# A change to a kernel

A Trainium2 kernel in raw Bass. Each change is traced through the code before it is run; then its result is given, and at the end why.

## The inputs

From the reference program:

~~~python
kernel_name = 'mk_seq_preln_d1_jaxref_r8_d3a063'
~~~

The reference program's inputs, by name, type and shape:

~~~text
L0_attn_hidden_states: float32 [16, 256, 128]
L0_attn_attn_norm_w: float32 [128]
L0_attn_Wq: float32 [128, 64]
L0_attn_Wk: float32 [128, 64]
L0_attn_Wv: float32 [128, 128]
L0_attn_Wg: float32 [128, 128]
L0_attn_Wgk1: float32 [128, 16]
L0_attn_Wgk2: float32 [16, 64]
L0_attn_bgk2: float32 [64]
L0_attn_gnorm_w: float32 [32]
L0_attn_Wo: float32 [128, 128]
L0_attn_mlp_norm_w: float32 [128]
L0_attn_W_gate: float32 [128, 352]
L0_attn_W_up: float32 [128, 352]
L0_attn_W_down: float32 [352, 128]
L0_ffn_ew: float32 [6, 3]
L0_ffn_act_w: float32 [6]
L0_ffn_We: float32 [20, 128, 128]
L0_ffn_be: float32 [20, 128]
L0_ffn_Wq: float32 [6, 128, 128]
L0_ffn_Wk: float32 [6, 128, 128]
L0_ffn_Wv: float32 [6, 128, 128]
L0_ffn_Wo: float32 [6, 128, 128]
L0_ffn_ln_g: float32 [128]
L0_ffn_ln_b: float32 [128]
~~~

## The kernel

This version passes the check below. Parts that the changes do not touch are left out, as marked.

~~~python
from contextlib import ExitStack
import numpy as np
import concourse.bass as bass
from concourse import mybir
ALU = mybir.AluOpType
ACT = mybir.ActivationFunctionType
AX_X = mybir.AxisListType.X
F32 = mybir.dt.float32
F32R = mybir.dt.float32r
BF16 = mybir.dt.bfloat16
U32 = mybir.dt.uint32
P = 128
D = 128
BATCH, T = 16, 256
TILES = BATCH * T // P
LN_EPS, RMS_EPS, FFN_LN_EPS = 1e-5, 1e-6, 1e-6
# ... lines 17 to 27 left out
NODES, MAX_PREV, EDGES = 6, 5, 20
H, DH = 8, 16
PAIRS = H // 2
KT = T // P
LIVE = 8
GROUPS = BATCH // LIVE
STEPS = NODES * LIVE * GROUPS
VW = 32
GCOL = 4
JH = H // 2
HALF = P // 2
PARTS = 3
KROWS = PARTS * DH
# ... lines 41 to 50 stand in the diff
    for c in range(NODES):
        n = min(c + 1, MAX_PREV)
        s = c - n
        out.append(dict(e=(at + n - 1, at, at + n // 2), src=(c - 1, s, s + n // 2)))
        at += n
    return out
GRAPH = graph()
# ... lines 58 to 62 left out
        self.sem, self.place, self.events = sem, place, events
    def at(self, n):
        return n * self.events + self.place
C_ID, C_CUM, C_MASK, C_MEAN, C_HEAD, C_STATE, C_SIGN, C_END = 0, 128, 256, 768, 896, 900, 1028, 1029
# ... lines 67 to 79 left out
def build(nc, a, consts, out):
    ds = bass.ds
    with ExitStack() as ctx:
# ... lines 83 to 86 left out
        bank = [ctx.enter_context(nc.psum_tensor(f"bank{n}", [P, 512], F32)) for n in range(8)]
# ... lines 88 to 90 left out
        ident = cst[:, C_ID:C_ID + P]
# ... lines 92 to 97 left out
        xall = sb("xall", [P, TILES, D])
# ... lines 99 to 109 left out
        w_fold = sb("w_fold", [P, NODES, 3, D])
        w_out = sb("w_out", [P, NODES, D])
        bcol = sb("bcol", [P, NODES, 3])
        nb5 = sb("nb5", [P, D])
        lng = sb("lng", [P, 2, D])
# ... lines 115 to 118 left out
        st = [sb(f"st{r}", [P, JH, 2 * T], F32R) for r in range(STACKS)]
        hl = [sb(f"hl{n}", [P, 4, T], F32R) for n in range(2)]
        qk = [sb(f"qk{n}", [P, 2, T])[:, :, :] for n in range(2)]
        mxp = [sb(f"mxp{n}", [P, KT, 2, MROW, JH], BF16) for n in range(2)]
        mrows = [sb(f"mrows{n}", [MCOLS, T], BF16) for n in range(2)]
# ... lines 124 to 130 stand in the diff
            def carve(*dims, rows=P):
                n = int(np.prod(dims))
                v = region[0:rows, at[0]:at[0] + n]
                at[0] += n
                assert at[0] <= UW, at[0]
                if len(dims) == 2:
                    v = v.rearrange("p (a b) -> p a b", a=dims[0])
                elif len(dims) == 3:
                    v = v.rearrange("p (a b c) -> p a b c", a=dims[0], b=dims[1])
                return v
            return carve, at
        carve, used = carver()
# ... lines 143 to 185 left out
        carve, used = carver()
# ... lines 187 to 189 left out
        wgk1T = carve(P, rows=RANK)
        wgk2 = carve(QK, rows=RANK)
        wqk = carve(2, NODES, D)
        assert used[0] <= until
        wqkv_raw = xT[:, 0:3 * NODES * D].rearrange("p (j n) -> p j n", j=3)
        wo_raw = xT[:, 18 * D:24 * D].rearrange("p (c n) -> p c n", c=NODES)
        weT = xT[:, 24 * D:30 * D].rearrange("p (b n) -> p b n", b=2)
# ... lines 197 to 213 stand in the diff
        node = carve(LIVE, NODES - 1, T)
        def names(text):
            return {n: sem(n) for n in text.split()}
        def chain(name, events):
            one, events = sem(name), events.split()
            return {e: Event(one, k + 1, len(events)) for k, e in enumerate(events)}
        L = names("x_first x_half x_in const_in wa_in gk_in wo_in mlp_in cols_in nodew_in scal_in ln_in")
        S = names("wa_ok we_t we_c fold_ps fold_ok be_t be_c "
                  "bias_w am0 eps_ok one_ok ones_ok heads_ok prep_d")
        A = names("xn_ok h_ok hT_ps hT_ok z_ps b_ps eb_ok qkp_ps qke_ok qbd_ok "
                  "v_ps v_ok g_ps eg_ok sg_ok keT_ps keT_ok kv_ps am_ok "
# ... lines 225 to 235 stand in the diff
        A.update(chain("heads", "sq_ok ms_ps msl_ok rstd_ok u_ok at_ps x2_ok ss_ok"))
        S.update(chain("gk", "gk1_t gk1_c gk_ps"))
        S.update(chain("bias", "bias_ps bias_c bo_ps bo_ok bias_f nb_b nb_ps"))
        B.update(chain("ctx", "raw_ok rawT_ps rec_ok ctxc_ok ctxT_ps ctxT_ok node_ps"))
# ... lines 240 to 243 left out
        out_d = out.rearrange("b t d -> (b t) d").rearrange("(n t p) d -> n p t d", t=KT, p=P)
        def col(v):
            return v.rearrange("(d a) -> d a", a=1)
        def slots(eng, body, prepare={}):
# ... lines 248 to 253 left out
            for n in range(ITERS - 1, ITERS + 2):
                body(*(m if m < ITERS else None for m in (n + 1, n, n - 1, n - 2)))
        class Step:
            def __init__(self, n):
                self.n = n
                self.c, self.lb = n % (NODES * LIVE) // LIVE, n % LIVE
                self.f = n // (NODES * LIVE) * LIVE + self.lb
                self.last = self.c == NODES - 1
            def nodes(self):
                whole, rest = divmod(self.n, NODES * LIVE)
                return whole * (NODES - 1) * LIVE + min(rest + 1, (NODES - 1) * LIVE)
            def uses(self, ring):
                return self.n // ring + 1
# ... lines 267 to 287 stand in the diff
            at = (bb * 2 + c // 2) * D
# ... lines 289 to 310 stand in the diff
            eng.tensor_tensor(frt[:, 0, :], frt[:, 0, :], fr, ALU.mult).then_inc(B["frd"].sem, 1)
# ... lines 312 to 329 stand in the diff
            sp.dma_start(cst[:, :], consts).then_inc(L["const_in"], 16)
            sp.dma_start(xall[:, 0:TPI, :], x_d[:, 0:TPI, :]).then_inc(L["x_first"], 16)
            sp.dma_start(cols[:, 0:1], col(a["L0_attn_attn_norm_w"])).then_inc(L["cols_in"], 16)
            sp.dma_start(cols[:, 1:2], col(a["L0_attn_mlp_norm_w"])).then_inc(L["cols_in"], 16)
            for h in range(GH):
                sp.dma_start(cols[DV * h:DV * h + DV, 2:3], col(a["L0_attn_gnorm_w"])).then_inc(L["cols_in"], 16)
            sp.dma_start(wa[:, 0:QK], a["L0_attn_Wq"]).then_inc(L["wa_in"], 16)
            sp.dma_start(wa[:, QK:2 * QK], a["L0_attn_Wk"]).then_inc(L["wa_in"], 16)
            sp.dma_start(wa[:, 2 * QK:2 * QK + D], a["L0_attn_Wv"]).then_inc(L["wa_in"], 16)
            sp.dma_start(wa[:, 2 * QK + D:], a["L0_attn_Wg"]).then_inc(L["wa_in"], 16)
            sp.dma_start(wo[:, :], a["L0_attn_Wo"]).then_inc(L["wo_in"], 16)
            sp.dma_start(wgu[:, 0, :], a["L0_attn_W_gate"]).then_inc(L["mlp_in"], 16)
            sp.dma_start(wgu[:, 1, :], a["L0_attn_W_up"]).then_inc(L["mlp_in"], 16)
            sp.dma_start(wd[:, 0:2, :], a["L0_attn_W_down"][0:256, :].rearrange("(m p) d -> p m d", p=P)).then_inc(L["mlp_in"], 16)
            sp.dma_start(wd[0:MROWS[2], 2, :], a["L0_attn_W_down"][256:MLP, :]).then_inc(L["mlp_in"], 16)
            sp.dma_start(xall[:, TPI:TILES // 2, :], x_d[:, TPI:TILES // 2, :]).then_inc(L["x_half"], 16)
            sp.dma_start(be_rows, a["L0_ffn_be"]).then_inc(L["nodew_in"], 16)
            sp.dma_start(we_raw, a["L0_ffn_We"].rearrange("e d n -> d e n")).then_inc(L["nodew_in"], 16)
# ... lines 348 to 350 left out
            sp.dma_start(wo_raw, a["L0_ffn_Wo"].rearrange("c d n -> d c n")).then_inc(L["nodew_in"], 16)
            sp.dma_start(xall[:, TILES // 2:, :], x_d[:, TILES // 2:, :]).then_inc(L["x_in"], 16)
            def stack(a):
                r, old = a.n % STACKS, at_slot(a.n, STACKS)
                if old is not None:
                    sp.wait_ge(B["x_ps"], old.n * UNITS + UNITS)
                for blk, (k, q) in enumerate(((K_HI, Q_HI), (K_HI, Q_LO), (K_LO, Q_HI))):
                    if blk == 0:
                        sp.wait_ge(B["hi_ok"], a.n + 1)
                    if blk == 1:
                        sp.wait_ge(B["lo_ok"], a.n + 1)
                    for s in range(2):
                        to = HALF * s + DH * blk
                        sp.dma_start(st[r][to:to + DH, :, :].bitcast(F32),
                                     hl[a.n % 2][HALF * s:HALF * s + HALF, k:q + 1:q - k, :].bitcast(F32))\
                            .then_inc(stacked[r], 16)
            def maxima_rows(m):
                old = at_slot(m.n, 2)
                if old is not None:
                    sp.wait_ge(B["x_ps"], old.n * UNITS + UNITS)
                else:
                    sp.wait_ge(S["ones_ok"], m.n + 1)
                sp.wait_ge(B["mt_ok"], m.n + 1)
# ... lines 374 to 386 stand in the diff
        def _(pool):
            pool.dma_start(scal[:, 0:18], a["L0_ffn_ew"].rearrange("a b -> (a b)").partition_broadcast(P)).then_inc(L["scal_in"], 16)
            pool.dma_start(scal[:, 18:24], a["L0_ffn_act_w"].partition_broadcast(P)).then_inc(L["scal_in"], 16)
            pool.dma_start(lng[:, 0, :], a["L0_ffn_ln_g"].partition_broadcast(P)).then_inc(L["ln_in"], 16)
            pool.dma_start(lng[:, 1, :], a["L0_ffn_ln_b"].partition_broadcast(P)).then_inc(L["ln_in"], 16)
# ... lines 392 to 394 left out
            for n in range(2):
                pool.memset(mst[n][:, :, :], 0.0).then_inc(S["ones_ok"], 1)
            pool.memset(ones[:, :], 1.0).then_inc(S["ones_ok"], 1)
            pool.wait_ge(L["const_in"], 16)
            pool.tensor_copy(identb[:, :], ident).then_inc(S["ones_ok"], 1)
            def first(f, i, k, j):
# ... lines 401 to 404 left out
                if i is not None:
# ... lines 406 to 408 left out
                    pool.tensor_tensor(xn, hh, xs.unsqueeze(2).to_broadcast([P, TPI, D]), ALU.mult).then_inc(A["xn_ok"], 1)
                if k is not None:
                    pool.wait_ge(A["rstd2_ok"].sem, A["rstd2_ok"].at(k))
                    pool.tensor_tensor(nn, x2, rr2.unsqueeze(2).to_broadcast([P, TPI, D]), ALU.mult).then_inc(A["n_ok"], 1)
                if k is not None:
                    tiles = xall[:, ds(TPI * k, TPI), :]
                    pool.tensor_tensor(tiles, x2, tiles, ALU.add).then_inc(A["res_ok"], 1)
            def split(a):
                to = hl[a.n % 2]
                old = at_slot(a.n, 2)
                if old is not None:
                    pool.wait_ge(stacked[old.n % STACKS], 96 * old.uses(STACKS))
                pool.wait_ge(B["qk_ok"], a.n + 1)
# ... lines 422 to 426 left out
            def split_maxima(m):
                old = at_slot(m.n, 2)
                if old is not None:
                    pool.wait_ge(B["mt_ps"], old.n + 1)
                pool.wait_ge(B["max_ok"], m.n * UNITS + UNITS)
# ... lines 432 to 437 left out
                pool.tensor_tensor(rest, flat, hi, ALU.subtract).then_inc(B["mrest_ok"], 1)
# ... lines 439 to 441 left out
                pool.tensor_tensor(low, rest, mid, ALU.subtract).then_inc(B["mlo_ok"], 1)
# ... lines 443 to 451 left out
            pool.wait_ge(A["xT_ok"], ITERS)
            for n in range(VALS):
# ... lines 454 to 473 stand in the diff
        @block.scalar
        def _(act):
# ... lines 476 to 479 left out
            act.activation(wgk1T, bank[6][0:RANK, 0:P], ACT.Copy).then_inc(S["gk1_c"].sem, 1)
            act.preload_act_table_set(LOGS)
            def first(f, i, k, j):
                if i is not None:
# ... lines 484 to 488 left out
                    act.activation(keT, bank[2][:, 0:TPI * QK].rearrange("p (t k) -> p t k", t=TPI), ACT.Copy).then_inc(A["keT_ok"], 1)
# ... lines 490 to 502 left out
                if i is not None:
                    act.wait_ge(A["g_ps"], i + 1)
                    act.activation(sg, bank[0][:, :], ACT.Tanh, scale=0.5).then_inc(A["eg_ok"], 1)
                if j is not None:
                    gate_tanh(j, 2)
                if k is not None:
# ... lines 509 to 511 left out
                    act.activation(nT, bank[5][:, :], ACT.Copy).then_inc(A["nT_ok"], 1)
                if f is not None:
                    act.wait_ge(A["hT_ps"], f + 1)
                    act.activation(hT, bank[5][:, :], ACT.Copy).then_inc(A["hT_ok"], 1)
                act.preload_act_table_set(LOGS)
                if f is not None:
                    act.wait_ge(A["za_ok"].sem, A["za_ok"].at(f))
                    act.activation(za, za, ACT.Exp).then_inc(A["e_ok"].sem, 1)
                    act.wait_ge(A["e_ok"].sem, A["e_ok"].at(f))
                    act.activation(za, za, ACT.Ln, bias=1.0).then_inc(A["l_ok"].sem, 1)
                if i is not None:
                    act.wait_ge(A["o_ps"].sem, A["o_ps"].at(i))
                    act.activation(osb, bank[0][:, :], ACT.Copy).then_inc(A["o_ok"].sem, 1)
# ... lines 525 to 528 left out
                if i is not None:
                    act.wait_ge(S["eps_ok"], 1)
                    act.wait_ge(A["ms_ps"].sem, A["ms_ps"].at(i))
                    act.activation(sq, bank[5][:, :], ACT.Ln, bias=eps_col[:, 0:1]).then_inc(A["msl_ok"].sem, 1)
                    act.wait_ge(A["msl_ok"].sem, A["msl_ok"].at(i))
                    act.activation(sq, sq, ACT.Exp, scale=-0.5).then_inc(A["rstd_ok"].sem, 1)
                if f is not None:
                    act.wait_ge(A["b_ps"], f + 1)
                    act.activation(eb, bank[1][:, :], ACT.Exp, scale=sign_col).then_inc(A["eb_ok"], 1)
                    act.wait_ge(A["v_ps"], f + 1)
                    act.activation(vsb, quads(4), ACT.Copy).then_inc(A["v_ok"], 1)
                if j is not None:
                    copy_xT(j)
            def inverse_root(v, r, n, ready, log, done, sems=A, scale=1.0):
                act.wait_ge(sems[ready].sem, sems[ready].at(n))
                act.activation(r, v, ACT.Ln, scale=scale).then_inc(sems[log].sem, 1)
                act.wait_ge(sems[log].sem, sems[log].at(n))
                act.activation(r, r, ACT.Exp, scale=-0.5).then_inc(sems[done].sem, 1)
            def copy_qk(a):
                act.wait_ge(B["qk_ps"], a.n + 1)
# ... lines 549 to 556 stand in the diff
            def gate_tanh(j, m):
                act.wait_ge(A["gate_ps"], j * MT + m + 1)
                if m == 2:
                    act.wait_ge(A["hid_ok"], j * MT + m - 1)
                act.activation(eg[0:MROWS[m], m % 2, :], bank[mlp_bank(m)][0:MROWS[m], :], ACT.Tanh, scale=0.5).then_inc(A["eg2_ok"], 1)
            def transposed_weights():
                act.wait_ge(S["be_t"], 1)
                act.activation(beT, bank[5][:, 0:EDGES], ACT.Copy).then_inc(S["be_c"], 1)
                for c in range(NODES):
                    act.wait_ge(S["we_t"], c + 1)
# ... lines 567 to 613 stand in the diff
        @block.vector
        def _(dve):
            def scale_q(c):
                return scal[:, 3 * c:3 * c + 1]
            def first(f, i, k, j):
# ... lines 619 to 626 left out
                if k is not None:
# ... lines 628 to 631 left out
                    dve.tensor_tensor(x2, quads(5), xn, ALU.add).then_inc(A["x2_ok"].sem, 1)
                if f is not None:
# ... lines 634 to 645 left out
                    dve.tensor_scalar(ve[:, 1, :], mv[:, 1, :], 1.0 + RMS_EPS, RMS_EPS * LN_EPS, ALU.mult, ALU.add).then_inc(A["ve_ok"].sem, 1)
                if k is not None:
                    dve.wait_ge(A["ss_ok"].sem, A["ss_ok"].at(k))
                    dve.tensor_scalar(ve2, ss, 1.0 / D, RMS_EPS, ALU.mult, ALU.add).then_inc(A["ve2_ok"].sem, 1)
# ... lines 650 to 733 left out
            def add_mlp(j):
                dve.wait_ge(A["y_ps"], j + 1)
                dve.wait_ge(A["res_ok"], j + 1)
                tiles = xall[:, ds(TPI * j, TPI), :]
# ... lines 738 to 764 left out
            def scores(i, t):
                dve.wait_ge(S["am0"], 1)
                dve.wait_ge(a_ps[t], i + 1)
                dve.copy_predicated(am[:, t, :], causal, bank[[4, 2][t % 2]][:, :]).then_inc(A["am_ok"], 1)
# ... lines 769 to 775 left out
            def scale_weights():
# ... lines 777 to 786 left out
                for c in range(NODES):
                    dve.wait_ge(S["fold_ps"], c + 1)
                    src = bank[3 + c % 2]
# ... lines 790 to 806 left out
            def node_biases():
                dve.wait_ge(S["bo_ps"].sem, S["bo_ps"].at(0))
                dve.tensor_tensor(bcol[:, :, 2:3], bank[7][:, 0:NODES].unsqueeze(2), scal[:, 18:24].unsqueeze(2), ALU.mult)\
# ... lines 810 to 812 left out
                dve.tensor_tensor(bcol[:, :, 2:3], bcol[:, :, 2:3], bprod[:, :, 3:4], ALU.add).then_inc(S["bias_f"].sem, 1)
                dve.wait_ge(S["bias_f"].sem, S["bias_f"].at(0))
                dve.tensor_copy(nb5w, bcol[:, NODES - 1, 2:3].to_broadcast([P, D])).then_inc(S["nb_b"].sem, 1)
# ... lines 816 to 822 stand in the diff
                    old = at_slot(s.n, 2)
# ... lines 824 to 845 stand in the diff
                dve.wait_ge(B["rec_ok"].sem, B["rec_ok"].at(d.n))
                dve.tensor_tensor(ctxc.rearrange("p t (h d) -> p (t h) d", h=H), t[:, :, 0:DH],
# ... lines 848 to 881 stand in the diff
        def _(pe):
            def mm(o, w, x, start=True, stop=True, skip=False):
                return pe.matmul(o, w, x, start=start, stop=stop, skip_group_check=skip)
            pe.wait_ge(L["const_in"], 16)
            pe.wait_ge(L["gk_in"], 48)
            pe.transpose(bank[6][0:RANK, 0:P], wgk1, ident).then_inc(S["gk1_t"].sem, 1)
            pe.wait_ge(S["gk1_c"].sem, S["gk1_c"].at(0))
            mm(bank[6][:, 128:128 + QK], wgk1T, wgk2).then_inc(S["gk_ps"].sem, 1)
            def first(f, i, k, j):
# ... lines 891 to 898 left out
                if i is not None:
                    pe.wait_ge(A["qke_ok"], i + 1)
                    mm(bank[0][:, :], wa[:, 2 * QK + D:], hT).then_inc(A["g_ps"], 1)
# ... lines 902 to 974 left out
                if f is not None:
                    mm(bank[2][:, :], wa[:, 0:2 * QK], hT).then_inc(A["qkp_ps"], 1)
# ... lines 977 to 979 left out
                if i is not None:
                    pe.wait_ge(A["sq_ok"].sem, A["sq_ok"].at(i))
                    mm(bank[5][:, :], mean_dv, sq).then_inc(A["ms_ps"].sem, 1)
# ... lines 983 to 989 left out
            def mlp_out(j):
                pe.wait_ge(A["si_ok"], j * MT + MT)
                for m in range(MT):
                    if m == MT - 1:
                        pe.wait_ge(A["hid_ok"], j * MT + MT)
                    for t in range(TPI):
                        n = mm(bank[mlp_bank(6)][:, t * P:(t + 1) * P], hid[0:MROWS[m], m, t * P:(t + 1) * P], wd[0:MROWS[m], m, :],
                               start=(m == 0 and t == 0), stop=(m == MT - 1), skip=True)
                n.then_inc(A["y_ps"], 1)
            def transpose_x1(j):
                pe.wait_ge(A["xn2_ok"], j + 1)
                for t in range(TPI):
                    n = pe.transpose(bank[mlp_bank(7)][:, t * P:(t + 1) * P], x1n[:, t, :], ident)
                n.then_inc(A["xT_ps"], 1)
            def source(s, n):
                return xT[:, s.f * T:s.f * T + T] if n < 0 else node[:, s.lb, n, :]
            def project_qk(a):
# ... lines 1007 to 1026 stand in the diff
                   qbd[:, :, t * P:(t + 1) * P]).then_inc(a_ps[t], 1)
            def gate(j, m):
                mm(bank[mlp_bank(m)][0:MROWS[m], :], wgu[:, 0, m * P:m * P + MROWS[m]], nT).then_inc(A["gate_ps"], 1)
            def up(j, m):
                mm(bank[mlp_bank(MT + m)][0:MROWS[m], :], wgu[:, 1, m * P:m * P + MROWS[m]], nT).then_inc(A["up_ps"], 1)
# ... lines 1032 to 1034 left out
            def fold_weights():
                pe.wait_ge(L["nodew_in"], 16 * 6)
                pe.transpose(bank[5][:, 0:EDGES], be_rows, ident[0:EDGES, 0:EDGES]).then_inc(S["be_t"], 1)
# ... lines 1038 to 1055 left out
            def biases():
                for c in range(NODES):
                    for j in range(3):
                        e = GRAPH[c]["e"][j]
                        k = mm(bank[6][:, 3 * c + j:3 * c + j + 1], stacked_heads(j, c), beT[:, e:e + 1])
                k.then_inc(S["bias_ps"].sem, 1)
            def node_biases():
                pe.wait_ge(S["bias_c"].sem, S["bias_c"].at(0))
                for c in range(NODES):
                    k = mm(bank[7][:, c:c + 1], wo_raw[:, c, :], bprod[:, c, 2:3])
                k.then_inc(S["bo_ps"].sem, 1)
            def last_bias():
# ... lines 1068 to 1175 stand in the diff
            node_slots(phase)
_INS = ['L0_attn_hidden_states', 'L0_attn_attn_norm_w', 'L0_attn_Wq', 'L0_attn_Wk', 'L0_attn_Wv', 'L0_attn_Wg', 'L0_attn_Wgk1',
        'L0_attn_Wgk2', 'L0_attn_bgk2', 'L0_attn_gnorm_w', 'L0_attn_Wo', 'L0_attn_mlp_norm_w', 'L0_attn_W_gate', 'L0_attn_W_up',
# ... lines 1179 to 1195 left out
~~~

## The check

Each version is built for the chip and then run in the instruction-level simulator with its race detector on. The run must end, and the outputs must be finite and agree with the reference within bounds. A version can fail by a data race, a semaphore race, a deadlock, NaN or inf, wrong values, a read of memory that it has not written, or a refusal by the build. The simulator fills memory that was never written with NaN and refuses most reads of bytes that still belong to an earlier tile.

## Change 1, to the kernel above

~~~diff
--- before.py
+++ after.py
@@ -41,10 +41,11 @@
 MROW = 3
 MCOLS = 2 * MROW * JH
 UNITS = 8
-S_AT, M_AT, V_AT, X_AT, D_AT, Z_AT = 2, 3, 3, 4, 5, 6
+S_AT, M_AT, X_AT, D_AT, Z_AT, W_AT = 2, 3, 4, 5, 6, 7
 STACKS = 5
 VALS = 3
-RING = (0, 1, 2, 3, 7)
+S_RING, X_RING = (0, 1, 2), (3, 4, 5)
+IN, OUT = 6, 7
 K_HI, K_LO, Q_HI, Q_LO = range(4)
 def graph():
     out, at = [], 0
@@ -124,7 +125,7 @@
         mst = [sb(f"mst{n}", [P, JH, T], BF16) for n in range(2)]
         ones = sb("ones", [P, P], BF16)
         identb = sb("identb", [P, P], BF16)
-        UW = 18600
+        UW = 21640
         region = sb("region", [P, UW])
         def carver():
             at = [0]
@@ -197,17 +198,18 @@
         be_rows = xT[0:EDGES, 30 * D:31 * D]
         carve, used = carver()
         vaug = [carve(KT, H * VW) for _ in range(VALS)]
-        probT = carve(KT * H, T)
+        probT = [carve(KT * H, T) for _ in range(2)]
         raw = carve(2 * T)
         rec = carve(KT * H)
         ctxc = carve(KT, D)
-        ctxT = [carve(T) for _ in range(2)]
+        ctxT = carve(T)
         mx = [carve(KT * 2 * JH) for _ in range(2)]
         mrest = carve(KT * 2 * JH)
         fy = carve(KT, D)
+        fyn = carve(KT, D)
         fst = carve(KT, 6)
-        fmv = carve(KT)
-        fsm = carve(3, KT)
+        fag = carve(KT, 2)
+        fmean = carve(KT)
         fve = carve(KT)
         fr = carve(KT)
         frt = carve(3, KT)
@@ -225,11 +227,11 @@
                   "n_ok nT_ps nT_ok gate_ps up_ps eg2_ok si_ok hid_ok y_ps res_ok x1_ok xn2_ok "
                   "xT_ps xT_ok t1_ok xa_ok")
         B = names("qk_ps v_ps2 qk_ok hi_ok lo_ok vals_ok s_ps max_ok mhi_ok mrest_ok mmid_ok mlo_ok mt_ps mt_ok x_ps exp_ok pv_ok "
-                  "node_ok vones fy_free out_stored last_stored")
+                  "node_ok vones out_ok out_stored last_stored")
         A.update(chain("ln1", "bn1 sm1 sd1 mv1 ve_ok rl ra rb rc rstd1_ok"))
         A.update(chain("rms2", "ve2_ok r2l r2a r2b r2c rstd2_ok"))
         A.update(chain("ln2", "bn2 sm2 sd2 mv2 ve3_ok r3l r3a r3b r3c rstd3_ok"))
-        B.update(chain("fin", "fin_read fbn fsm fsd fve_ok frl fra frb frc frd fr_ok fc_ok fyn_ok fg_ok fb_ok"))
+        B.update(chain("fin", "fin_read fbn fag_ok fve_ok frl fra frb frc frd fr_ok fnb_ok fyn_ok fg_ok fb_ok"))
         A.update(chain("logsig", "zb_ok za_ok e_ok l_ok gl_ok"))
         A.update(chain("state", "kvs_ok s2_ok s3_ok"))
         A.update(chain("outs", "o_ps o_ok"))
@@ -267,21 +269,12 @@
         def at_slot(t, behind):
             return Step(t - behind) if 0 <= t - behind < STEPS else None
         def node_slots(body):
-            for t in range(STEPS + Z_AT):
-                body(t, *(at_slot(t, n) for n in (0, S_AT, M_AT, X_AT, D_AT, Z_AT)))
-        def ring_place(t, k, kind, s):
-            return 16 * t + 4 * k + 2 * kind + s
-        def ring_bank(t, k, kind, s):
-            return bank[RING[ring_place(t, k, kind, s) % len(RING)]]
-        def bank_free(pe, t, k, kind, s):
-            p = ring_place(t, k, kind, s) - len(RING)
-            while p >= 0:
-                step = at_slot(p // 16, (S_AT, X_AT)[p // 2 % 2])
-                if step is not None:
-                    done = B["exp_ok"] if p // 2 % 2 else B["max_ok"]
-                    pe.wait_ge(done, step.n * UNITS + p // 4 % 4 * 2 + p % 2 + 1)
-                    return
-                p -= len(RING)
+            for t in range(STEPS + W_AT):
+                body(t, *(at_slot(t, n) for n in (0, S_AT, M_AT, X_AT, D_AT, Z_AT, W_AT)))
+        def s_bank(s, k, e):
+            return bank[S_RING[(s.n * UNITS + 2 * k + e) % len(S_RING)]]
+        def x_bank(x, k, e):
+            return bank[X_RING[(x.n * UNITS + 2 * k + e) % len(X_RING)]]
         def unit(k):
             return k // 2, k % 2
         def update(bb, c):
@@ -289,22 +282,15 @@
             return bank[[3, 1][c % 2]][0:QK, at:at + D]
         def final_norm(eng, z):
             f = z.f
-            eng.wait_ge(B["fbn"].sem, B["fbn"].at(f))
-            eng.tensor_tensor(fsm[:, 0, :], fst[:, :, 1], fst[:, :, 4], ALU.add)
-            eng.tensor_tensor(fsm[:, 1, :], fst[:, :, 1], fst[:, :, 4], ALU.subtract)
-            eng.tensor_tensor(fsm[:, 2, :], fst[:, :, 2], fst[:, :, 5], ALU.add).then_inc(B["fsm"].sem, 1)
-            eng.wait_ge(B["fsm"].sem, B["fsm"].at(f))
-            eng.tensor_tensor(fsm[:, 1, :], fsm[:, 1, :], fsm[:, 1, :], ALU.mult)
-            eng.tensor_scalar(fmv, fsm[:, 0, :], 0.5, None, ALU.mult)
-            eng.tensor_scalar(fsm[:, 2, :], fsm[:, 2, :], 4.0 / D, 4.0 * FFN_LN_EPS, ALU.mult, ALU.add).then_inc(B["fsd"].sem, 1)
-            eng.wait_ge(B["fsd"].sem, B["fsd"].at(f))
-            eng.tensor_tensor(fve, fsm[:, 2, :], fsm[:, 1, :], ALU.add).then_inc(B["fve_ok"].sem, 1)
+            eng.wait_ge(B["fag_ok"].sem, B["fag_ok"].at(f))
+            eng.tensor_scalar(fmean, fag[:, :, 0], -1.0, None, ALU.mult)
+            eng.tensor_scalar(fve, fag[:, :, 1], 1.0, FFN_LN_EPS, ALU.mult, ALU.add).then_inc(B["fve_ok"].sem, 1)
         def final_root(eng, z):
             f = z.f
             eng.wait_ge(B["fra"].sem, B["fra"].at(f))
             eng.tensor_tensor(frt[:, 0, :], fr, fr, ALU.mult)
             eng.tensor_scalar(frt[:, 1, :], fr, 1.5, None, ALU.mult)
-            eng.tensor_scalar(frt[:, 2, :], fve, -0.125, None, ALU.mult).then_inc(B["frb"].sem, 1)
+            eng.tensor_scalar(frt[:, 2, :], fve, -0.5, None, ALU.mult).then_inc(B["frb"].sem, 1)
             eng.wait_ge(B["frb"].sem, B["frb"].at(f))
             eng.tensor_tensor(frt[:, 0, :], frt[:, 0, :], frt[:, 2, :], ALU.mult).then_inc(B["frc"].sem, 1)
             eng.wait_ge(B["frc"].sem, B["frc"].at(f))
@@ -312,18 +298,16 @@
             eng.wait_ge(B["frd"].sem, B["frd"].at(f))
             eng.tensor_tensor(fr, frt[:, 0, :], frt[:, 1, :], ALU.add).then_inc(B["fr_ok"].sem, 1)
             eng.wait_ge(B["fr_ok"].sem, B["fr_ok"].at(f))
-            eng.tensor_tensor(fy, fy, fmv.unsqueeze(2).to_broadcast([P, KT, D]), ALU.subtract).then_inc(B["fc_ok"].sem, 1)
-            eng.wait_ge(B["fc_ok"].sem, B["fc_ok"].at(f))
-            eng.tensor_tensor(fy, fy, fr.unsqueeze(2).to_broadcast([P, KT, D]), ALU.mult).then_inc(B["fyn_ok"].sem, 1)
-        def final_scale(eng, z):
-            f = z.f
+            eng.tensor_tensor(fmean, fmean, fr, ALU.mult).then_inc(B["fnb_ok"].sem, 1)
+        def final_scale(eng, w):
+            f = w.f
             tiles = xall[:, ds(f * KT, KT), :]
             eng.wait_ge(B["fyn_ok"].sem, B["fyn_ok"].at(f))
-            eng.tensor_tensor(fy, fy, lng[:, 0:1, :].to_broadcast([P, KT, D]), ALU.mult).then_inc(B["fg_ok"].sem, 1)
+            eng.tensor_tensor(fyn, fyn, lng[:, 0:1, :].to_broadcast([P, KT, D]), ALU.mult).then_inc(B["fg_ok"].sem, 1)
             eng.wait_ge(B["fg_ok"].sem, B["fg_ok"].at(f))
-            eng.tensor_tensor(fy, fy, lng[:, 1:2, :].to_broadcast([P, KT, D]), ALU.add).then_inc(B["fb_ok"].sem, 1)
+            eng.tensor_tensor(fyn, fyn, lng[:, 1:2, :].to_broadcast([P, KT, D]), ALU.add).then_inc(B["fb_ok"].sem, 1)
             eng.wait_ge(B["fb_ok"].sem, B["fb_ok"].at(f))
-            eng.tensor_tensor(tiles, fy, tiles, ALU.add).then_inc(B["fy_free"], 1)
+            eng.tensor_tensor(tiles, fyn, tiles, ALU.add).then_inc(B["out_ok"], 1)
         block = ctx.enter_context(nc.Block())
         @block.sync
         def _(sp):
@@ -374,13 +358,13 @@
                 for s in range(2):
                     of = s * MROW * JH
                     sp.dma_start(mst[m.n % 2][HALF * s:HALF * s + MROW, :, :], mrows[m.n % 2][of:of + MROW * JH, :]).then_inc(m_in[m.n % 2], 16)
-            def phase(t, a, s, m, x, d, z):
+            def phase(t, a, s, m, x, d, z, w):
                 if m is not None:
                     maxima_rows(m)
                 if a is not None:
                     stack(a)
             node_slots(phase)
-            sp.wait_ge(B["fy_free"], BATCH + 1)
+            sp.wait_ge(B["out_ok"], BATCH)
             sp.dma_start(out_d[BATCH - 1], xall[:, (BATCH - 1) * KT:BATCH * KT, :]).then_inc(B["last_stored"], 16)
             sp.wait_ge(B["last_stored"], 16)
         @block.gpsimd
@@ -454,20 +438,19 @@
                 v = vaug[n].rearrange("p k (h w) -> p k h w", w=VW)
                 pool.memset(v[:, :, :, DH + 1:], 0.0)
                 pool.memset(v[:, :, :, DH:DH + 1], 1.0).then_inc(B["vones"], 1)
-            pool.memset(fy, 0.0).then_inc(B["fy_free"], 1)
-            def phase(t, a, s, m, x, d, z):
+            def phase(t, a, s, m, x, d, z, w):
                 if m is not None:
                     split_maxima(m)
+                if w is not None and w.last and w.n < STEPS - 1:
+                    final_scale(pool, w)
+                    pool.wait_ge(B["out_ok"], w.f + 1)
+                    pool.dma_start(out_d[w.f], xall[:, w.f * KT:w.f * KT + KT, :]).then_inc(B["out_stored"], 16)
                 here = z is not None and z.last and z.n < STEPS - 1
                 if here:
                     final_norm(pool, z)
+                    final_root(pool, z)
                 if a is not None:
                     split(a)
-                if here:
-                    final_root(pool, z)
-                    final_scale(pool, z)
-                    pool.wait_ge(B["fy_free"], z.f + 2)
-                    pool.dma_start(out_d[z.f], xall[:, z.f * KT:z.f * KT + KT, :]).then_inc(B["out_stored"], 16)
             pool.wait_ge(L["ln_in"], 32)
             node_slots(phase)
             pool.wait_ge(B["out_stored"], 16 * (BATCH - 1))
@@ -549,8 +532,8 @@
                 old = at_slot(a.n, 2)
                 if old is not None:
                     act.wait_ge(B["lo_ok"], old.n + 1)
-                act.activation(qk[a.n % 2][:, 0, :], bank[6][:, 0:T], ACT.Identity, bias=bcol[:, a.c, 1:2])
-                act.activation(qk[a.n % 2][:, 1, :], bank[6][:, T:2 * T], ACT.Identity, bias=bcol[:, a.c, 0:1]).then_inc(B["qk_ok"], 1)
+                act.activation(qk[a.n % 2][:, 0, :], bank[IN][:, 0:T], ACT.Identity, bias=bcol[:, a.c, 1:2])
+                act.activation(qk[a.n % 2][:, 1, :], bank[IN][:, T:2 * T], ACT.Identity, bias=bcol[:, a.c, 0:1]).then_inc(B["qk_ok"], 1)
             def copy_xT(j):
                 act.wait_ge(A["xT_ps"], j + 1)
                 act.activation(xT[:, ds(j * TOK, TOK)], bank[mlp_bank(7)][:, :], ACT.Copy).then_inc(A["xT_ok"], 1)
@@ -567,47 +550,55 @@
                     if c >= 2:
                         act.wait_ge(S["fold_ps"], c - 1)
                     act.activation(weT[:, c % 2, :], bank[6 + c % 2][:, 0:3 * D], ACT.Copy).then_inc(S["we_c"], 1)
-            def exps(t, x, k):
+            def exps(x, k):
                 g, kt = unit(k)
-                for s in range(2):
-                    u = x.n * UNITS + 2 * k + s
+                for e in range(2):
+                    u = x.n * UNITS + 2 * k + e
                     act.wait_ge(B["x_ps"], u + 1)
-                    if x.n > 0 and kt == 0 and s == 0:
-                        act.wait_ge(B["pv_ok"], 2 * (x.n - 1) + g + 1)
-                    to = probT[:, kt * H:kt * H + H, :].rearrange("p (j s) q -> p j s q", s=2)[:, 2 * g:2 * g + 2, s, :]
-                    act.activation(to, ring_bank(t, k, 1, s)[:, :].rearrange("p (j q) -> p j q", j=2), ACT.Exp).then_inc(B["exp_ok"], 1)
+                    if x.n > 1 and k == 0 and e == 0:
+                        act.wait_ge(B["pv_ok"], x.n - 1)
+                    to = probT[x.n % 2][:, kt * H:kt * H + H, :].rearrange("p (j s) q -> p j s q", s=2)[:, 2 * g:2 * g + 2, e, :]
+                    act.activation(to, x_bank(x, k, e)[:, :].rearrange("p (j q) -> p j q", j=2), ACT.Exp).then_inc(B["exp_ok"], 1)
             def copy_node(z):
                 act.wait_ge(B["node_ps"].sem, B["node_ps"].at(z.n))
-                act.activation(node[:, z.lb, z.c, :], bank[4 + z.n % 2][:, T:2 * T], ACT.Identity, bias=bcol[:, z.c, 2:3])\
+                act.activation(node[:, z.lb, z.c, :], bank[OUT][:, T:2 * T], ACT.Identity, bias=bcol[:, z.c, 2:3])\
                     .then_inc(B["node_ok"], 1)
             def copy_vals(m):
                 act.wait_ge(B["v_ps2"], m.n + 1)
                 if m.n < VALS:
                     act.wait_ge(B["vones"], m.n + 1)
                 v = vaug[m.n % VALS].rearrange("p k (h w) -> p k h w", w=VW)
-                act.activation(v[:, :, :, 0:DH], bank[6][:, 0:T].rearrange("p (k h d) -> p k h d", k=KT, h=H), ACT.Copy).then_inc(B["vals_ok"], 1)
+                act.activation(v[:, :, :, 0:DH], bank[IN][:, 0:T].rearrange("p (k h d) -> p k h d", k=KT, h=H), ACT.Copy).then_inc(B["vals_ok"], 1)
             def copy_ctxT(d):
                 act.wait_ge(B["ctxT_ps"].sem, B["ctxT_ps"].at(d.n))
-                act.activation(ctxT[d.n % 2], bank[4 + d.n % 2][:, 0:T], ACT.Copy).then_inc(B["ctxT_ok"].sem, 1)
-            def phase(t, a, s, m, x, d, z):
-                if x is not None:
-                    exps(t, x, 0)
+                act.activation(ctxT, bank[OUT][:, 0:T], ACT.Copy).then_inc(B["ctxT_ok"].sem, 1)
+            def final_rows(z):
+                act.wait_ge(B["fnb_ok"].sem, B["fnb_ok"].at(z.f))
+                if z.f > 0:
+                    act.wait_ge(B["out_ok"], z.f)
+                for t in range(KT):
+                    n = act.activation(fyn[:, t, :], fy[:, t, :], ACT.Identity, scale=fr[:, t:t + 1], bias=fmean[:, t:t + 1])
+                n.then_inc(B["fyn_ok"].sem, 1)
+            def phase(t, a, s, m, x, d, z, w):
                 if z is not None and not z.last:
                     copy_node(z)
+                if x is not None:
+                    exps(x, 0)
+                    exps(x, 1)
+                if z is not None and z.last:
+                    inverse_root(fve, fr, z.f, "fve_ok", "frl", "fra", B)
                 if a is not None:
                     copy_qk(a)
                 if x is not None:
-                    exps(t, x, 1)
+                    exps(x, 2)
+                if d is not None:
+                    copy_ctxT(d)
                 if m is not None:
                     copy_vals(m)
                 if x is not None:
-                    exps(t, x, 2)
+                    exps(x, 3)
                 if z is not None and z.last:
-                    inverse_root(fve, fr, z.f, "fve_ok", "frl", "fra", B, 0.25)
-                if d is not None:
-                    copy_ctxT(d)
-                if x is not None:
-                    exps(t, x, 3)
+                    final_rows(z)
             slots(act, first)
             act.preload_act_table_set(LOGS)
             node_slots(phase)
@@ -816,7 +807,7 @@
             def last_bias():
                 dve.wait_ge(S["nb_ps"].sem, S["nb_ps"].at(0))
                 dve.tensor_copy(nb5[:, :], bank[6][:, 256:256 + D]).then_inc(S["prep_d"], 1)
-            def maxes(t, s, k):
+            def maxes(s, k):
                 qt, g = unit(k)
                 for e in range(2):
                     dve.wait_ge(B["s_ps"], s.n * UNITS + 2 * k + e + 1)
@@ -824,22 +815,22 @@
                     if old is not None and k == 0 and e == 0:
                         dve.wait_ge(B["mlo_ok"], old.n + 1)
                     to = (qt * 2 + e) * JH + 2 * g
-                    dve.tensor_reduce(mx[s.n % 2][:, to:to + 2], ring_bank(t, k, 0, e)[:, :].rearrange("p (j k) -> p j k", j=2), AX_X, ALU.max,
+                    dve.tensor_reduce(mx[s.n % 2][:, to:to + 2], s_bank(s, k, e)[:, :].rearrange("p (j k) -> p j k", j=2), AX_X, ALU.max,
                                       negate=True).then_inc(B["max_ok"], 1)
             def copy_raw(d):
-                dve.wait_ge(B["pv_ok"], 2 * d.n + 2)
+                dve.wait_ge(B["pv_ok"], d.n + 1)
                 if d.n > 0:
                     dve.wait_ge(B["rawT_ps"].sem, B["rawT_ps"].at(d.n - 1))
-                dve.tensor_copy(raw, bank[4 + d.n % 2][:, :]).then_inc(B["raw_ok"].sem, 1)
+                dve.tensor_copy(raw, bank[OUT][:, :]).then_inc(B["raw_ok"].sem, 1)
             def copy_rows(m):
                 dve.wait_ge(B["mt_ps"], m.n + 1)
                 old = at_slot(m.n, 2)
                 if old is not None:
                     dve.wait_ge(m_in[old.n % 2], 32 * old.uses(2))
-                dve.tensor_copy(mrows[m.n % 2][:, :], bank[4 + (m.n + 1) % 2][0:MCOLS, 0:P].bitcast(BF16)).then_inc(B["mt_ok"], 1)
+                dve.tensor_copy(mrows[m.n % 2][:, :], bank[IN][0:MCOLS, 0:P].bitcast(BF16)).then_inc(B["mt_ok"], 1)
             def normalise(d):
                 dve.wait_ge(B["rawT_ps"].sem, B["rawT_ps"].at(d.n))
-                t = bank[4 + d.n % 2][:, :].rearrange("p (a w) -> p a w", w=VW)
+                t = bank[OUT][:, :].rearrange("p (a w) -> p a w", w=VW)
                 dve.reciprocal(rec, t[:, :, DH]).then_inc(B["rec_ok"].sem, 1)
                 if d.n > 0:
                     dve.wait_ge(B["ctxT_ps"].sem, B["ctxT_ps"].at(d.n - 1))
@@ -848,34 +839,39 @@
                                   rec.unsqueeze(2).to_broadcast([P, KT * H, DH]), ALU.mult).then_inc(B["ctxc_ok"].sem, 1)
             def final_sum(z):
                 dve.wait_ge(B["node_ps"].sem, B["node_ps"].at(z.n))
-                dve.wait_ge(B["fy_free"], z.f + 1)
-                dve.tensor_tensor(fy, bank[4 + z.n % 2][:, T:2 * T].rearrange("p (t d) -> p t d", t=KT),
+                if z.f > 0:
+                    dve.wait_ge(B["fyn_ok"].sem, B["fyn_ok"].at(z.f - 1))
+                dve.tensor_tensor(fy, bank[OUT][:, T:2 * T].rearrange("p (t d) -> p t d", t=KT),
                                   nb5[:, :].unsqueeze(1).to_broadcast([P, KT, D]), ALU.add).then_inc(B["fin_read"].sem, 1)
                 dve.wait_ge(B["fin_read"].sem, B["fin_read"].at(z.f))
                 for t in range(KT):
                     k = dve.bn_stats(fst[:, t, :], fy[:, t, :])
                 k.then_inc(B["fbn"].sem, 1)
-            def phase(t, a, s, m, x, d, z):
+                dve.wait_ge(B["fbn"].sem, B["fbn"].at(z.f))
+                for t in range(KT):
+                    k = dve.bn_aggr(fag[:, t, :], fst[:, t, :])
+                k.then_inc(B["fag_ok"].sem, 1)
+            def phase(t, a, s, m, x, d, z, w):
                 if s is not None:
-                    maxes(t, s, 0)
+                    maxes(s, 0)
                 if z is not None and z.last:
                     final_sum(z)
                     if z.n == STEPS - 1:
-                        dve.wait_ge(L["ln_in"], 32)
                         final_norm(dve, z)
                         final_root(dve, z)
-                        final_scale(dve, z)
-                if d is not None:
-                    copy_raw(d)
+                if w is not None and w.n == STEPS - 1:
+                    dve.wait_ge(L["ln_in"], 32)
+                    final_scale(dve, w)
                 if s is not None:
-                    maxes(t, s, 1)
+                    maxes(s, 1)
                 if m is not None:
                     copy_rows(m)
                 if d is not None:
+                    copy_raw(d)
                     normalise(d)
                 if s is not None:
-                    maxes(t, s, 2)
-                    maxes(t, s, 3)
+                    maxes(s, 2)
+                    maxes(s, 3)
             slots(dve, first, {0: biases, 1: node_biases, 2: last_bias})
             node_slots(phase)
         @block.tensor
@@ -1007,20 +1003,23 @@
                 g = GRAPH[a.c]["src"]
                 if a.c > 0:
                     pe.wait_ge(B["node_ok"], Step(a.n - LIVE).nodes())
+                m = at_slot(a.n, M_AT)
                 if a.n > 0:
                     pe.wait_ge(B["qk_ok"], a.n)
-                old = at_slot(a.n, M_AT)
-                if old is not None:
-                    pe.wait_ge(B["vals_ok"], old.n)
-                mm(bank[6][:, 0:T], w_fold[:, a.c, 1, :], source(a, g[1]))
-                mm(bank[6][:, T:2 * T], w_fold[:, a.c, 0, :], source(a, g[0])).then_inc(B["qk_ps"], 1)
+                if m is not None:
+                    pe.wait_ge(B["mt_ok"], m.n + 1)
+                    if m.n > 0:
+                        pe.wait_ge(B["vals_ok"], m.n)
+                mm(bank[IN][:, 0:T], w_fold[:, a.c, 1, :], source(a, g[1]))
+                mm(bank[IN][:, T:2 * T], w_fold[:, a.c, 0, :], source(a, g[0])).then_inc(B["qk_ps"], 1)
             def project_v(m, a):
                 if a is not None:
                     pe.wait_ge(B["qk_ok"], a.n + 1)
-                elif m.n > 0:
+                else:
+                    pe.wait_ge(B["mt_ok"], m.n + 1)
                     pe.wait_ge(B["vals_ok"], m.n)
                 for kt in range(KT):
-                    k = mm(bank[6][:, kt * P:(kt + 1) * P], source(m, GRAPH[m.c]["src"][2])[:, kt * P:(kt + 1) * P], w_fold[:, m.c, 2, :])
+                    k = mm(bank[IN][:, kt * P:(kt + 1) * P], source(m, GRAPH[m.c]["src"][2])[:, kt * P:(kt + 1) * P], w_fold[:, m.c, 2, :])
                 k.then_inc(B["v_ps2"], 1)
             def heads_scores(i, t):
                 mm(bank[[4, 2][t % 2]][:, :].rearrange("p (h c) -> p h c", h=GH), ke[:, t * P:(t + 1) * P],
@@ -1068,108 +1067,114 @@
                 pe.wait_ge(S["nb_b"].sem, S["nb_b"].at(0))
                 mm(bank[6][:, 256:256 + D], nb5w, ident).then_inc(S["nb_ps"].sem, 1)
                 pe.wait_ge(S["prep_d"], 1)
-            def scores(t, s, k):
+            def scores(s, k):
                 qt, g = unit(k)
                 r = s.n % STACKS
                 if k == 0:
                     pe.wait_ge(stacked[r], 96 * s.uses(STACKS))
                 for e in range(2):
-                    bank_free(pe, t, k, 0, e)
+                    before = s.n * UNITS + 2 * k + e - len(S_RING)
+                    if before >= 0:
+                        pe.wait_ge(B["max_ok"], before + 1)
                 for n in range(2):
                     for e in range(2):
                         rows, j = slice(HALF * e, HALF * e + KROWS), 2 * g + n
-                        i = mm(ring_bank(t, k, 0, e)[:, n * T:n * T + T], st[r][rows, j, T + qt * P:T + qt * P + P], st[r][rows, j, 0:T])
+                        i = mm(s_bank(s, k, e)[:, n * T:n * T + T], st[r][rows, j, T + qt * P:T + qt * P + P], st[r][rows, j, 0:T])
                         if n == 1:
                             i.then_inc(B["s_ps"], 1)
-            def weights(t, x, k):
+            def weights(x, k):
                 g, kt = unit(k)
                 r = x.n % STACKS
                 if k == 0:
                     pe.wait_ge(m_in[x.n % 2], 32 * x.uses(2))
                 for e in range(2):
                     rows = slice(HALF * e, HALF * e + HALF)
-                    bank_free(pe, t, k, 1, e)
-                    mm(ring_bank(t, k, 1, e)[:, :].rearrange("p (j q) -> p j q", j=2), ones[rows, :], mst[x.n % 2][rows, 2 * g:2 * g + 2, :], stop=False, skip=True)
+                    before = x.n * UNITS + 2 * k + e - len(X_RING)
+                    if before >= 0:
+                        pe.wait_ge(B["exp_ok"], before + 1)
+                    mm(x_bank(x, k, e)[:, :].rearrange("p (j q) -> p j q", j=2), ones[rows, :], mst[x.n % 2][rows, 2 * g:2 * g + 2, :], stop=False, skip=True)
                 for n in range(2):
                     for e in range(2):
                         rows, j = slice(HALF * e, HALF * e + KROWS), 2 * g + n
-                        i = mm(ring_bank(t, k, 1, e)[:, n * T:n * T + T], st[r][rows, j, kt * P:kt * P + P], st[r][rows, j, T:2 * T],
+                        i = mm(x_bank(x, k, e)[:, n * T:n * T + T], st[r][rows, j, kt * P:kt * P + P], st[r][rows, j, T:2 * T],
                                start=False, skip=True)
                         if n == 1:
                             i.then_inc(B["x_ps"], 1)
             def transpose_maxima(m):
                 pe.wait_ge(B["mlo_ok"], m.n + 1)
-                out_free(m.n - 1)
-                to = bank[4 + (m.n + 1) % 2][0:MCOLS, 0:P].bitcast(BF16)
+                if m.n > 0:
+                    pe.wait_ge(B["vals_ok"], m.n)
+                else:
+                    pe.wait_ge(B["qk_ok"], M_AT)
+                to = bank[IN][0:MCOLS, 0:P].bitcast(BF16)
                 for qt in range(KT):
                     k = pe.transpose(to[:, qt * P:qt * P + P], mxp[m.n % 2][:, qt, :, :, :].rearrange("p s a j -> p (s a j)"), identb[:, :])
                 k.then_inc(B["mt_ps"], 1)
-            def out_free(n):
-                if n >= 2:
-                    old = Step(n - 2)
+            def pv(d):
+                pe.wait_ge(B["exp_ok"], d.n * UNITS + UNITS)
+                pe.wait_ge(B["vals_ok"], d.n + 1)
+                if d.n > 0:
+                    old = Step(d.n - 1)
                     if old.last:
                         pe.wait_ge(B["fin_read"].sem, B["fin_read"].at(old.f))
                     else:
                         pe.wait_ge(B["node_ok"], old.nodes())
-            def pv(x, g):
-                pe.wait_ge(B["exp_ok"], x.n * UNITS + 4 * (g + 1))
-                if g == 0:
-                    pe.wait_ge(B["vals_ok"], x.n + 1)
-                    out_free(x.n)
-                    if x.n + 1 < STEPS:
-                        pe.wait_ge(B["mt_ok"], x.n + 2)
-                for kt in range(KT):
-                    for j in range(GCOL):
-                        h = g * GCOL + j
-                        k = mm(bank[4 + x.n % 2][32 * j:32 * j + 32, g * T:(g + 1) * T], vaug[x.n % VALS][:, kt, VW * h:VW * h + VW],
-                               probT[:, kt * H + h, :], start=(kt == 0), stop=(kt == KT - 1), skip=True)
+                for g in range(2):
+                    for kt in range(KT):
+                        for j in range(GCOL):
+                            h = g * GCOL + j
+                            k = mm(bank[OUT][32 * j:32 * j + 32, g * T:(g + 1) * T], vaug[d.n % VALS][:, kt, VW * h:VW * h + VW],
+                                   probT[d.n % 2][:, kt * H + h, :], start=(kt == 0), stop=(kt == KT - 1), skip=True)
                 k.then_inc(B["pv_ok"], 1)
             def transpose_raw(d):
                 pe.wait_ge(B["raw_ok"].sem, B["raw_ok"].at(d.n))
                 for qt in range(KT):
                     for g in range(2):
                         to = (qt * 2 + g) * P
-                        k = pe.transpose(bank[4 + d.n % 2][:, to:to + P], raw[:, g * T + qt * P:g * T + (qt + 1) * P], ident)
+                        k = pe.transpose(bank[OUT][:, to:to + P], raw[:, g * T + qt * P:g * T + (qt + 1) * P], ident)
                 k.then_inc(B["rawT_ps"].sem, 1)
             def transpose_ctx(d):
                 pe.wait_ge(B["ctxc_ok"].sem, B["ctxc_ok"].at(d.n))
                 for qt in range(KT):
-                    k = pe.transpose(bank[4 + d.n % 2][:, qt * P:(qt + 1) * P], ctxc[:, qt, :], ident)
+                    k = pe.transpose(bank[OUT][:, qt * P:(qt + 1) * P], ctxc[:, qt, :], ident)
                 k.then_inc(B["ctxT_ps"].sem, 1)
             def project(d):
-                to, prev, ctx_n = bank[4 + d.n % 2], source(d, GRAPH[d.c]["src"][0]), ctxT[d.n % 2]
+                to, prev = bank[OUT], source(d, GRAPH[d.c]["src"][0])
                 pe.wait_ge(B["ctxT_ok"].sem, B["ctxT_ok"].at(d.n))
                 if not d.last:
                     mm(to[:, T:2 * T], w_res[:, d.c, :], prev, stop=False)
-                    mm(to[:, T:2 * T], w_out[:, d.c, :], ctx_n, start=False).then_inc(B["node_ps"].sem, 1)
+                    mm(to[:, T:2 * T], w_out[:, d.c, :], ctxT, start=False).then_inc(B["node_ps"].sem, 1)
                 else:
                     for t in range(KT):
                         r, o = slice(t * P, (t + 1) * P), slice(T + t * P, T + (t + 1) * P)
                         mm(to[:, o], prev[:, r], w_res[:, d.c, :], stop=False)
-                        k = mm(to[:, o], ctx_n[:, r], w_out[:, d.c, :], start=False)
+                        k = mm(to[:, o], ctxT[:, r], w_out[:, d.c, :], start=False)
                     k.then_inc(B["node_ps"].sem, 1)
-            def phase(t, a, s, m, x, d, z):
-                for k in range(4):
+            def phase(t, a, s, m, x, d, z, w):
+                for k in range(2):
                     if s is not None:
-                        scores(t, s, k)
+                        scores(s, k)
                     if x is not None:
-                        weights(t, x, k)
-                    if k == 0 and d is not None:
-                        pv(d, 1)
-                    if k == 0 and a is not None:
-                        project_qk(a)
-                    if k == 1 and m is not None:
-                        transpose_maxima(m)
-                    if k == 1 and d is not None:
-                        transpose_raw(d)
-                    if k == 1 and m is not None:
-                        project_v(m, a)
-                    if k == 2 and x is not None:
-                        pv(x, 0)
-                    if k == 2 and d is not None:
-                        transpose_ctx(d)
-                    if k == 3 and d is not None:
-                        project(d)
+                        weights(x, k)
+                if m is not None:
+                    transpose_maxima(m)
+                if d is not None:
+                    pv(d)
+                if a is not None:
+                    project_qk(a)
+                if d is not None:
+                    transpose_raw(d)
+                for k in range(2, 4):
+                    if x is not None:
+                        weights(x, k)
+                    if s is not None:
+                        scores(s, k)
+                if d is not None:
+                    transpose_ctx(d)
+                if m is not None:
+                    project_v(m, a)
+                if d is not None:
+                    project(d)
             slots(pe, first, {0: biases, 1: node_biases, 2: last_bias})
             pe.wait_ge(A["xT_ok"], ITERS)
             pe.wait_ge(S["ones_ok"], 4)
~~~

### Trace

1. Hunks in order.
   - Constants: stages are S 2, M 3, X 4, D 5, Z 6, new W 7. `RING` becomes `S_RING` (0,1,2) and `X_RING` (3,4,5), with `IN, OUT = 6, 7`.
   - `UW` goes from 18600 to 21640.
   - Carves: `probT` is doubled, `ctxT` is single, and `fyn`, `fag`, `fmean` are new.
   - Semaphores: `fy_free` becomes `out_ok`; the `fin` chain is rewritten.
   - `node_slots` passes `w`; `ring_bank` is replaced by `s_bank` and `x_bank`.
   - `final_norm`, `final_root` and `final_scale` are reworked, with scaling one phase later and on `fyn`.
   - sync waits `out_ok`; gpsimd is reordered and its `fy` memset removed.
   - scalar: `exps`, `copy_node` and `copy_ctxT` are altered and `final_rows` is new.
   - vector: `final_sum` gains `bn_aggr`, and the last scaling moves to `w`.
   - tensor: `project_qk`, `project_v`, `transpose_maxima`, `pv` and the phase order change; `out_free` is removed.

2. Space. `probT` adds 16·256 = 4096 words, `fyn` adds 256, and one `ctxT` of 256 goes. `carve` asserts against `UW`, but buffers outside `region` are left out, so no total of all the buffers can be formed.

3. Score ring. Does `scores` overwrite an unread bank? Unit u waits `max_ok` ≥ u-2, which is unit u-3, the previous user of that bank. For s=0, units 0, 1 and 2 have no wait and units 3 to 7 do. For s=95 the last unit is 767, which waits for unit 764. `maxes(s,2)` supplies unit 4 before `scores(s,3)` needs it, and its own input `scores(s,2)` is issued earlier. The weight ring has the same shape with `exp_ok`: `weights(x,3)` needs units 3 and 4, and `exps(x,2)` supplies unit 4 without needing `weights(x,3)`. Both rings hold.

4. Bank IN, phase t=10 (a=10, m=7). `transpose_maxima(7)` waits `vals_ok` 7, so the copy of step 6 is done. `project_qk(10)` waits `qk_ok` 10 and `mt_ok` 8. `project_v` waits `qk_ok` 11. At t=3, `qk_ok` 3 covers steps 0, 1 and 2. In the tail with `a` None, `project_v` waits `mt_ok` itself. Each rewrite of bank 6 follows its reader.

5. Bank OUT, d=5. `pv(5)` waits for node 4 through `node_ok`, or through `fin_read` after a last step. `transpose_raw` waits `raw_ok`, `transpose_ctx` waits `ctxc_ok`, and `project` waits `ctxT_ok`. In `pv`, g=0 finishes both `kt` trips in its quadrant before g=1 starts; the Trainium skill's PSUM page says a start clears the bits of the whole bank on the quadrants written, so the finished half keeps its data.

6. Single `ctxT` and double `probT`. `copy_ctxT(d)` waits `ctxT_ps(d)`. That follows `pv(d)`, which waited for the node result of `project(d-1)`, the previous reader of `ctxT`. `exps(x,0)` waits `pv_ok` ≥ x-1, which covers step x-2, the last reader of that `probT`. The same wait covers `vaug` for m-3, since x=m-1. No hazard is found there.

7. Engine cycles, a last-step phase. The vector queue runs `final_sum`, then `maxes(s,1)` and `copy_rows`; gpsimd runs `split_maxima`, `final_scale(w)`, `final_norm`, `final_root`, `split`; scalar runs `inverse_root` before `copy_qk`. `fag_ok` needs only vector work, `fve_ok` then `fra` then `fnb_ok` follow, and `project_qk` needs `copy_rows`, which follows `final_sum`. No cycle appears.

8. Buffers of the final norm. `final_sum(z)` waits `fyn_ok` of f-1, so ACT has read `fy`, `fr` and `fmean`. `final_rows(z)` waits `out_ok` ≥ f, so `fyn` is free. As data these are guarded, provided the waits mean what their names say.

9. Do they mean it? The names come from `chain`: `one, events = sem(name), events.split()` gives every event of a chain one semaphore, and `at(n)` returns `n * self.events + self.place`. The `fin` chain now has 14 events: `fin_read` 1, `fbn` 2, `fag_ok` 3, `fve_ok` 4, `frl` 5, `fra` 6, `frb` 7, `frc` 8, `frd` 9, `fr_ok` 10, `fnb_ok` 11, `fyn_ok` 12, `fg_ok` 13, `fb_ok` 14. A wait is sound only if increments occur in that total order, all 14 for f before the first for f+1.

10. First two finished batches. Steps 40 and 41 have c=5, with f=0 and f=1. At t=46, z is step 40, and `final_rows` raises `fin` to 12. At t=47, w is step 40 and z is step 41.
    - gpsimd runs `final_scale(w)`: it waits 12, multiplies `fyn` by `lng` with an increment meant as 13, waits `fg_ok` at 13, adds with an increment meant as 14, waits 14, then adds into `xall`.
    - vector runs `final_sum(z)`: it waits `node_ps` and, as f>0, `fyn_ok.at(0)` = 12. Its add then increments `fin` through `fin_read`, meant as 15.

11. Does anything order vector's `fin_read` for f=1 after gpsimd's `fg_ok` and `fb_ok` for f=0? The removed line `dve.wait_ge(B["fy_free"], z.f + 1)` did, because `fy_free` rose after the last wait of the chain. Its replacement stops at 12. `maxes(s,0)` before it waits `s_ps` and `mlo_ok` of step s-2, which belongs to gpsimd's previous phase. `node_ps(41)` comes from `project` at t=46, ahead of gpsimd's t=47 work. `out_ok` is awaited by ACT, gpsimd and sync only. Nothing orders them.

12. Consequence. From 12, either engine may make the value 13. If vector does, gpsimd's `fg_ok` wait passes on `fin_read` and its add may read `fyn` before the multiply has finished. The Trainium skill's GPSIMD page says consecutive Pool instructions are no barrier between cores and that completion gates only what waits on its semaphore. Likewise vector's own wait for 15 counts gpsimd's two increments. The same pairing recurs for each later f in a run of last steps, and at f=15 on gpsimd's f=14.

13. `out_ok` itself: gpsimd adds 15, and vector adds the sixteenth after `fyn_ok` of f=15, which followed `out_ok` ≥ 15. That one is ordered.

14. Weighing. Rings, banks and queues close. The shared `fin` counter does not: two engines' increments are unordered while both engines wait on it, on every schedule, first at t=47. A data race on `fyn` could follow only when the wait passes early, so it ranks behind. The forecast is a semaphore race, on `fin`, between `fin_read` of one batch and `fg_ok`/`fb_ok` of the batch before.

Verdict before the run: it fails with a semaphore race (chance of passing: 5 in 100).

### Result

The version failed with a semaphore race.

~~~text
SemaphoreRace: Pool (I-2086) waits for semaphore $186 fin >= 13, which can be met by DVE (I-8309) (incremented it to 13) and also by Pool (I-2084) (incremented it to 14): on hardware the wait may pass after either.
~~~

## Trying a fix

Steps 11 and 12 found it: Pool's I-2086 is the `fg_ok` wait for `fin` >= 13, DVE's I-8309 is `fin_read` making 13, and Pool's I-2084 is the multiply making 14. The repair must give `fg_ok` and `fb_ok` a semaphore that `fin_read` never raises.

~~~diff
--- before.py
+++ after.py
@@ -232,5 +232,6 @@
         A.update(chain("rms2", "ve2_ok r2l r2a r2b r2c rstd2_ok"))
         A.update(chain("ln2", "bn2 sm2 sd2 mv2 ve3_ok r3l r3a r3b r3c rstd3_ok"))
-        B.update(chain("fin", "fin_read fbn fag_ok fve_ok frl fra frb frc frd fr_ok fnb_ok fyn_ok fg_ok fb_ok"))
+        B.update(chain("fin", "fin_read fbn fag_ok fve_ok frl fra frb frc frd fr_ok fnb_ok fyn_ok"))
+        B.update(chain("fin_scale", "fg_ok fb_ok"))
         A.update(chain("logsig", "zb_ok za_ok e_ok l_ok gl_ok"))
         A.update(chain("state", "kvs_ok s2_ok s3_ok"))
~~~

`fin` now ends each batch at `fyn_ok`, which `final_sum` awaits before the next `fin_read`. On `fin_scale`, Pool makes 30 increments in order; vector's two for f=15 follow through `fyn_ok`, whose writer waited for `out_ok` >= 15. The scaling of one batch still overlaps the next. One more semaphore is used, and 186 lies below the 256 on the core, of which some are reserved. The remaining risk is a fault in left-out lines that the first stop hid. Chance of passing: 90 in 100.

The patched version passed the check.

The run confirms that `fin` and the new `fin_scale` each pass the detector; the patched version was not run on a chip. The patch cures the fault and gives up nothing of the change. "The repair must give" is too strong: `dve.wait_ge(B["out_ok"], z.f)` in `final_sum` for f>0 would also order the counts, at the cost of the overlap. In the forecast, 186 is the number of `fin`, not a total of semaphores.

## Why change 1 failed

By the detector's rule, an increment that Pool's wait for `fin` >= 13 does not count is safe only if ordered after that wait or after the increments that the wait counted. DVE's was neither; in the passing kernel its wait for `fy_free` put it after the wait.

Chip harm is unclear (not run). An early pass only lets a Pool add start before the completion of the Pool instruction ahead of it, on the same partitions. The GPSIMD page's stale reads are across different cores.

The trace in hindsight. Steps 9 to 11 decided it: the chain's numbering, then DVE's `final_sum` at t=47 with no wait on `fg_ok` or `fb_ok`. Step 9's "A wait is sound only if increments occur in that total order" is too strict: the increments that a wait counts may come in any order. So "Likewise" in step 12 adds no second fault: vector's wait for 15 needs `fin_read`, `fg_ok` and `fb_ok`, all three, and the next increment, `fbn`, follows that wait.

In step 12, "its add may read `fyn` before the multiply has finished" holds by the quoted page only between cores: one core may start the add while another still multiplies. Here both instructions cover the same partitions from start 0, so each core reads what it wrote itself. No race on `fyn` follows from that rule; the `fyn` race ranked behind in step 14 is unsupported by it.

Step 2 rested on left-out lines and said so; the patched version keeps the sizes and passed, so they fit. In step 7, "`fag_ok` needs only vector work" is too narrow: `final_sum` also waits `node_ps` and, for f>0, `fyn_ok`, and it follows `maxes(s, 0)`, where there is one, which waits `s_ps`; no cycle comes of it.

To carry over. When a change lets one batch's tail overlap the next batch's head, check every counter whose events span both: if an increment that some wait does not count is ordered neither after that wait nor after the increments that the wait counts, split the chain or add a wait.
